# A change to a kernel

A Trainium2 kernel in Tile. Each change is traced through the code before it is run; then its result is given, and at the end why.

## The inputs

From the reference program:

~~~python
kernel_name = 'mk_sandwich_d1_jaxref_r2_b403cd'
_drawn_inputs = setup_inputs
def setup_inputs(seed: int=0):
    np.random.seed(seed)
    _w = jnp.asarray
    def _L0_attn_setup():
        import jax, jax.numpy as jnp
        import numpy as np
        H = 16
        W = 64
        NEG = -1000000000.0
        def _neighborhood(t, nb):
            tp = jnp.pad(t, ((0, 0), (W, W), (0, 0), (0, 0)))
            idx = jnp.arange(nb)[:, None] * W + jnp.arange(3 * W)[None, :]
            return tp[:, idx]
        key = jax.random.key(seed)
        k0, k1, k2 = jax.random.split(key, 3)
        B, N, C = (2, 2048, 512)
        x = jax.random.normal(k0, (B, N, C), dtype=jnp.float32)
        w_qkv = jax.random.normal(k1, (C, 3 * C), dtype=jnp.float32) * 0.02
        w_out = jax.random.normal(k2, (C, C), dtype=jnp.float32) * 0.02
        b_out = jnp.zeros((C,), dtype=jnp.float32)
        return {'x': x, 'w_qkv': w_qkv, 'w_out': w_out, 'b_out': b_out}
    _L0_attn_in = _L0_attn_setup()
    def _L0_ffn_setup():
        import jax, jax.numpy as jnp
        import numpy as np
        B, N, D = (4, 1024, 512)
        SPARSITY = 0.01
        key = jax.random.key(seed)
        k1, k2, k3 = jax.random.split(key, 3)
        x = jax.random.normal(k1, (B, N, D), dtype=jnp.float32)
        spatial = jax.random.normal(k2, (D, D), dtype=jnp.float32) * 0.02
        freq = jnp.fft.fft(spatial, axis=-1)
        k = int(D * SPARSITY)
        mag = jnp.abs(freq)
        kth = jax.lax.top_k(mag, k)[0][:, -1:]
        w_sparse = jnp.where(mag >= kth, freq, 0.0 + 0j)
        bias = jax.random.normal(k3, (D,), dtype=jnp.float32) * 0.01
        return {'x': x, 'w_freq_real': jnp.real(w_sparse).astype(jnp.float32), 'w_freq_imag': jnp.imag(w_sparse).astype(jnp.float32), 'bias': bias}
    _L0_ffn_in = _L0_ffn_setup()
    _d = {'L0_attn_x': _L0_attn_in['x'], 'L0_attn_w_qkv': _L0_attn_in['w_qkv'], 'L0_attn_w_out': _L0_attn_in['w_out'], 'L0_attn_b_out': _L0_attn_in['b_out'], 'L0_ffn_w_freq_real': _L0_ffn_in['w_freq_real'], 'L0_ffn_w_freq_imag': _L0_ffn_in['w_freq_imag'], 'L0_ffn_bias': _L0_ffn_in['bias']}
    _x0 = _d['L0_attn_x']
    _d['L0_attn_x'] = jax.random.normal(jax.random.fold_in(jax.random.key(seed), 1), (2, 8192, 512), dtype=_x0.dtype)
    del _x0
    return _d
def setup_inputs(seed=0):
    import zlib
    import numpy as np
    out = dict(_drawn_inputs(seed))
    spreads = {'L0_attn_b_out': (0.0, 0.1)}
    factors = {'L0_ffn_bias': 8.0}
    for name, (base, spread) in spreads.items():
        noise = np.random.default_rng([zlib.crc32(name.encode()), seed]).standard_normal(out[name].shape)
        drawn = base * np.exp(spread * noise) if base else spread * noise
        out[name] = jnp.asarray(drawn.astype(out[name].dtype))
    for name, factor in factors.items():
        out[name] = (out[name] * factor).astype(out[name].dtype)
    return out
~~~

## The kernel

This version passes the check below.

~~~python
import math
from collections import defaultdict
from contextlib import ExitStack
import numpy as np
import concourse.bass as bass
import concourse.tile as tile
from concourse import mybir
from concourse.masks import make_identity
from concourse._compat import with_exitstack
F32 = mybir.dt.float32
F32R = mybir.dt.float32r
AF = mybir.ActivationFunctionType
ALU = mybir.AluOpType
AX = mybir.AxisListType
P = 128
H = 16
W = 64
HALF = W // 2
EPS = 1e-5
MASKED = -1e30
LOWEST = -3e38
TB = 512
NB = TB // P
WIN = P + W
@with_exitstack
def kernel_body(
    ctx: ExitStack,
    tc: tile.TileContext,
    x: bass.AP,
    w_qkv: bass.AP,
    w_out: bass.AP,
    b_out: bass.AP,
    f_bias: bass.AP,
    xt: bass.AP,
    quads: bass.AP,
    edge_rows: bass.AP,
    edge_cols: bass.AP,
    dft: bass.AP,
    masks: bass.AP,
    fold: bass.AP,
    out: bass.AP,
):
    nc = tc.nc
    B, N, C = x.shape
    DH = C // H
    KC = C // P
    R = P // DH
    NCHUNK = N // TB
    NG = N // W
    SCALE = DH**-0.5
    K0 = NG
    BACK = P - HALF
    KW = NG + BACK + TB + HALF
    const = ctx.enter_context(tc.tile_pool(name="const", bufs=1))
    dram = ctx.enter_context(tc.tile_pool(name="dram", bufs=1, space=bass.MemoryType.DRAM))
    ident = const.tile([P, P], F32, name="ident")
    make_identity(nc, ident)
    identr = const.tile([P, P], F32R, name="identr")
    nc.vector.tensor_copy(identr, ident)
    neghalf = const.tile([P, NB], F32, name="neghalf")
    nc.gpsimd.memset(neghalf, -0.5)
    qkd = [[dram.tile([4, P, N], F32, name=f"qkd_{b}_{c}") for c in range(KC)] for b in range(B)]
    kgd = [dram.tile([KC, 2, P, NG], F32, name=f"kgd_{b}") for b in range(B)]
    vd = [dram.tile([N, C], F32, name=f"vd_{b}") for b in range(B)]
    attd = [dram.tile([KC, 2, P, N], F32, name=f"attd_{b}") for b in range(B)]
    wfd = dram.tile([C, C], F32, name="wfd")
    def passes(ps, pairs):
        terms = []
        for (wh, wl), (mh, ml) in pairs:
            terms += [(wh, mh), (wh, ml), (wl, mh)]
        for i, (w, m) in enumerate(terms):
            nc.tensor.matmul(ps, w, m, start=(i == 0), stop=(i == len(terms) - 1))
    def mean_rstd(pool, mv, n, name):
        r = pool.tile([P, NB], F32, tag="rstd", name=f"rstd_{name}", bufs=6)
        nc.gpsimd.tensor_scalar_add(r[:, :n], mv[:, :, 1], EPS)
        nc.gpsimd.tensor_tensor(r[:, :n], r[:, :n], neghalf[:, :n], ALU.pow)
        return r
    def stats(pool, mv, src, name):
        bs = pool.tile([P, 6], F32, tag="bs", name=f"bs_{name}", bufs=4)
        nc.vector.bn_stats(bs, src)
        nc.vector.bn_aggr(mv, bs)
    order = [(b, n) for b in range(B) for n in range(NCHUNK)]
    NK = len(order)
    units = [(b, n, c) for b, n in order for c in range(KC)]
    NU = len(units)
    ctx.enter_context(tc.manual_schedule())
    early = ctx.enter_context(ExitStack())
    early_ps = ctx.enter_context(ExitStack())
    ps_s = early_ps.enter_context(tc.tile_pool(name="ps_s", bufs=3, space=bass.MemoryType.PSUM))
    ks, qbufs, zd = [], [], []
    fixed, QS, MX = {}, {}, {}
    def inside(u):
        return 0 <= u < NU
    def heads(ap):
        return ap.rearrange("(r d) t -> d r t", d=DH)
    def key_query_tiles(pool, which):
        if "fold" not in fixed:
            fixed["fold"] = pool.tile([P, KW], F32, name="fold_f")
            nc.sync.dma_start(out=fixed["fold"][96:P, :], in_=fold)
        t = fixed["fold"]
        for c in which:
            k = pool.tile([P, R, KW], F32R, name=f"ks_{c}")
            q = pool.tile([P, R, TB], F32R, name=f"qs_{c}")
            nc.gpsimd.memset(q[96:P].bitcast(F32), 0.0)
            nc.vector.tensor_copy(k[96:P], t[96:P, :].unsqueeze(1).to_broadcast([P - 96, R, KW]))
            ks.append(k)
            qbufs.append(q)
    def early_tiles(kp):
        mask = fixed["mask"] = kp.tile([P, 3, WIN], F32, name="mask")
        nc.sync.dma_start(out=mask, in_=masks.rearrange("v q k -> q v k"))
        key_query_tiles(kp, (0, 1))
        zd.append(dram.tile([4, R, TB], F32, name="zd"))
        nc.sync.dma_start(out=zd[0], in_=qbufs[0][96 : 96 + 4].bitcast(F32))
    def load_unit(u, g):
        if not inside(u):
            return
        b, n, c = units[u]
        qs = QS[u] = qbufs[u % len(qbufs)]
        lo, hi = n * TB - BACK, (n + 1) * TB + HALF
        a, z = max(lo, 0), min(hi, N)
        if g == 0:
            nc.sync.dma_start(out=qs[96 : 96 + 4].bitcast(F32), in_=zd[0])
            if a > lo:
                nc.gpsimd.memset(ks[c][0:96, :, K0 : K0 + a - lo].bitcast(F32), 0.0)
            if z < hi:
                nc.gpsimd.memset(ks[c][0:96, :, K0 + z - lo : KW].bitcast(F32), 0.0)
        q, k = [(0, 2), (0, 3), (1, 2)][g]
        rows = slice(g * DH, (g + 1) * DH)
        nc.sync.dma_start(out=qs[rows].bitcast(F32), in_=heads(qkd[b][c][q, :, n * TB : (n + 1) * TB]))
        nc.sync.dma_start(
            out=ks[c][rows, :, K0 + a - lo : K0 + z - lo].bitcast(F32), in_=heads(qkd[b][c][k, :, a:z])
        )
        if n == 0:
            nc.sync.dma_start(out=ks[c][rows, :, 0:NG].bitcast(F32), in_=heads(kgd[b][c, k - 2]))
    def scores(u, i):
        b, n, c = units[u]
        j, r = divmod(i, R)
        if i == 0:
            MX[u] = fixed["wk"].tile([P, NB, 2, R], F32, tag="mx", name=f"mx_{u}", bufs=3)
        mx = MX[u]
        ps = ps_s.tile([P, NB, P], F32, tag="s", name=f"s_{u}_{i}").rearrange("p j q -> p (j q)")
        ps = ps[:, 0 : 2 * WIN].rearrange("p (i w) -> p i w", i=2)
        k = ks[c][:, r, :]
        both = bass.AP(tensor=k.tensor, offset=k.offset, ap=[k.ap[0], [K0 + W + j * P, 2], [1, WIN]])
        nc.tensor.matmul(ps, QS[u][:, r, j * P : (j + 1) * P], both, start=True, stop=True)
        nc.vector.tensor_reduce(mx[:, j, 0, r : r + 1], ps[:, 0, 0:NG], AX.X, ALU.max)
        variant = 0 if n == 0 and j == 0 else 2 if n == NCHUNK - 1 and j == NB - 1 else 1
        junk = fixed["wk"].tile([P, WIN], F32, tag="junk", name=f"junk_{u}_{i}")
        nc.vector.tensor_tensor_reduce(
            junk, ps[:, 1, :], fixed["mask"][:, variant, :], 1.0, LOWEST, ALU.add, ALU.max, mx[:, j, 1, r : r + 1]
        )
    def negate(u):
        mx = MX.pop(u)
        mm = fixed["wk"].tile([P, NB, 2, 2 * R], F32R, tag="mm", name=f"mm_{u}")
        flat = mx.rearrange("p j g r -> p j (g r)")
        nc.vector.tensor_scalar_mul(mm[:, :, 0], flat, -1.0)
        nc.vector.scalar_tensor_tensor(mm[:, :, 1], flat, -1.0, mm[:, :, 0], ALU.mult, ALU.subtract)
        MX[u] = mm
    def maxima(u):
        mm = MX.pop(u)
        pool, tag = (ps_s, "s") if u == 0 else (fixed["ps_n"], "n")
        pm = pool.tile([P, NB, P], F32, tag=tag, name=f"pm_{u}")[0 : 4 * R]
        for j in range(NB):
            nc.tensor.matmul(pm[:, j], mm[:, j].rearrange("p i k -> p (i k)"), identr, start=True, stop=True)
        mr = fixed["wk"].tile([4 * R, TB], F32R, tag="mr", name=f"mr_{u}", bufs=1)
        nc.scalar.copy(mr, pm.rearrange("k j q -> k (j q)"))
        MX[u] = mr
    def store_maxima(u):
        md = dram.tile([4 * R, TB], F32, tag="md", name=f"md_{u}", bufs=3)
        nc.sync.dma_start(out=md, in_=MX.pop(u).bitcast(F32))
        MX[u] = md
    def fold_maxima(u):
        nc.sync.dma_start(
            out=QS[u][96 : 96 + 4].bitcast(F32), in_=MX.pop(u).rearrange("(k r) t -> k r t", r=R)
        )
    with ExitStack() as cx:
        wp = cx.enter_context(tc.tile_pool(name="wp", bufs=1))
        ld = cx.enter_context(tc.tile_pool(name="ld", bufs=2))
        ps_t = cx.enter_context(tc.tile_pool(name="ps_t", bufs=1, space=bass.MemoryType.PSUM))
        ps_m = cx.enter_context(tc.tile_pool(name="ps_m", bufs=4, space=bass.MemoryType.PSUM))
        wh = wp.tile([P, KC, 3 * C], F32R, name="wh")
        wl = wp.tile([P, KC, 3 * C], F32R, name="wl")
        xs, raw, spread, xT, kgs = {}, {}, {}, {}, {}
        def load_x(k):
            if k < NK:
                b, n = order[k]
                xs[k] = ld.tile([P, NB, C], F32, tag="x", name=f"x_{k}", bufs=1)
                nc.sync.dma_start(
                    out=xs[k], in_=x[b, n * TB : (n + 1) * TB, :].rearrange("(j p) c -> p j c", p=P)
                )
        def load_xt(k):
            if k < NK:
                b, n = order[k]
                raw[k] = ld.tile([P, KC, TB], F32, tag="xt", name=f"xt_{k}")
                nc.sync.dma_start(
                    out=raw[k], in_=xt[b, :, n * TB : (n + 1) * TB].rearrange("(k p) t -> p k t", p=P)
                )
        def moments(k):
            st = {}
            def measure(j):
                if j == 0:
                    st["mv"] = ld.tile([P, NB, 2], F32, tag="mv", name=f"mv_{k}")
                stats(ld, st["mv"][:, j], xs[k][:, j], f"x{k}_{j}")
            def finish():
                load_x(k + 1)
                both = st["both"] = ld.tile([P, 2, NB], F32, tag="both", name=f"both_{k}")
                nc.gpsimd.tensor_copy(both[:, 0], st["mv"][:, :, 0])
                nc.gpsimd.tensor_scalar_add(both[:, 1], st["mv"][:, :, 1], EPS)
                nc.gpsimd.tensor_tensor(both[:, 1], both[:, 1], neghalf, ALU.pow)
            def turn():
                pt = ps_t.tile([P, P], F32, tag="t", name=f"pt_{k}")[0 : 2 * NB]
                nc.tensor.transpose(pt, st["both"].rearrange("p i j -> p (i j)"), ident)
                row = ld.tile([2 * NB, P], F32, tag="row", name=f"row_{k}")
                nc.scalar.copy(row, pt)
                rowd = st["rowd"] = dram.tile([2, TB], F32, tag="rowd", name=f"rowd_{k}", bufs=2)
                nc.sync.dma_start(out=rowd.rearrange("i (j t) -> (i j) t", t=P), in_=row)
            def fetch():
                spread[k] = ld.tile([P, 2, TB], F32, tag="spread", name=f"spread_{k}")
                nc.sync.dma_start(out=spread[k], in_=st["rowd"].partition_broadcast(P))
            return [lambda j=j: measure(j) for j in range(NB)] + [finish, turn, fetch]
        def normalize(k, kc):
            t, (mean, r) = raw[k][:, kc], (spread[k][:, i] for i in range(2))
            nc.vector.tensor_tensor(t, t, mean, ALU.subtract)
            nc.gpsimd.tensor_tensor(t, t, r, ALU.mult)
        def split_tokens(k, kc):
            if kc == 0:
                xT[k] = [ld.tile([P, KC, TB], F32R, tag=f"xT{i}", name=f"xT{i}_{k}") for i in range(2)]
            t = raw[k][:, kc]
            hi, lo = (a[:, kc] for a in xT[k])
            nc.scalar.copy(hi, t)
            nc.vector.tensor_tensor(lo, t, hi, ALU.subtract)
            if kc == KC - 1:
                load_xt(k + 2)
        second = moments(1)
        with tc.tile_pool(name="setup", bufs=1, side="right") as sp:
            HC = C // 2
            KH = HC // P
            def load(src, name):
                t = sp.tile(list(src.shape), F32, name=name)
                nc.sync.dma_start(out=t, in_=src)
                return t
            def halves(ap):
                return ap.rearrange("(t p) o -> p t o", p=P)
            def split(src, name):
                hi = sp.tile(list(src.shape), F32R, name=f"{name}_h")
                lo = sp.tile(list(src.shape), F32R, name=f"{name}_l")
                nc.scalar.copy(hi, src)
                nc.vector.tensor_tensor(lo, src, hi, ALU.subtract)
                return hi, lo
            def folded(which, ops):
                q = [load(halves(quads[which, i]), f"quad_{which}_{i}") for i in (0, 3, 1, 2)]
                first, s, d = ops
                nc.vector.tensor_tensor(q[0], q[0], q[1], first)
                nc.vector.tensor_tensor(q[2], q[2], q[3], first)
                nc.vector.tensor_tensor(q[1], q[s[0]], q[s[1]], s[2])
                nc.vector.tensor_tensor(q[3], q[d[0]], q[d[1]], d[2])
                return q[1], q[3]
            er = load(edge_rows.rearrange("(a i) o -> a i o", a=1), "er")
            ec = load(halves(edge_cols), "ec")
            a_cos, b_sin = folded(0, (ALU.add, (0, 2, ALU.add), (0, 2, ALU.subtract)))
            cos = load(halves(dft[0]), "dft_0")
            a_cos, cos = split(a_cos, "ac"), split(cos, "cos")
            a_sin, b_cos = folded(1, (ALU.subtract, (0, 2, ALU.add), (2, 0, ALU.subtract)))
            nc.vector.tensor_tensor(a_sin[0:1, 0], er[:, 0], er[:, 1], ALU.add)
            nc.vector.tensor_tensor(b_cos[:, :, 0], ec[:, :, 0], ec[:, :, 1], ALU.add)
            nc.vector.tensor_tensor(b_sin[:, :, 0], ec[:, :, 2], ec[:, :, 3], ALU.subtract)
            nc.vector.tensor_tensor(b_sin[0:1, 0], er[:, 3], er[:, 2], ALU.subtract)
            sin = load(halves(dft[1]), "dft_1")
            load_x(0)
            a_sin, sin, b_cos, b_sin = (
                split(t, name) for t, name in ((a_sin, "as"), (sin, "sin"), (b_cos, "bc"), (b_sin, "bs"))
            )
            def product(ps, terms, cols):
                passes(
                    ps,
                    [
                        ((a[0][:, k, cols], a[1][:, k, cols]), (f[0][:, k], f[1][:, k]))
                        for a, f in terms
                        for k in range(KH)
                    ],
                )
            pieces = {}
            def load_weights(i, c):
                cols = slice(i * C + c * P, i * C + (c + 1) * P)
                t = pieces[i, c] = sp.tile([P, KC, P], F32, tag="raw", name=f"w_{i}_{c}", bufs=4)
                nc.sync.dma_start(out=t, in_=w_qkv[:, cols].rearrange("(k p) o -> p k o", p=P))
            def split_weights(i, c):
                t = pieces[i, c]
                cols = slice(i * C + c * P, i * C + (c + 1) * P)
                nc.scalar.copy(wh[:, :, cols], t)
                nc.vector.tensor_tensor(wl[:, :, cols], t, wh[:, :, cols], ALU.subtract)
            parts = [(i, c) for c in range(KC) for i in range(2)] + [(2, c) for c in range(KC)]
            for i, p in enumerate(parts[:4]):
                load_weights(*p)
                if i == 1:
                    load_xt(0)
            def weights(i):
                split_weights(*parts[i])
                if i + 4 < len(parts):
                    load_weights(*parts[i + 4])
            first = moments(0)
            todo = [
                [lambda: weights(0), lambda: weights(1)],
                first[5:] + [lambda: load_xt(1)],
                [lambda: weights(2), lambda: weights(3)],
                [lambda: normalize(0, 0), lambda: normalize(0, 1), lambda: weights(4)],
                [lambda: split_tokens(0, 0), lambda: normalize(0, 2), lambda: split_tokens(0, 1), lambda: normalize(0, 3)],
                [lambda: split_tokens(0, 2), lambda: split_tokens(0, 3), lambda: weights(5), *second[:2]],
                [*second[2:5], lambda: weights(6), lambda: weights(7)],
                [lambda i=i: weights(i) for i in range(8, 12)],
            ]
            for step in first[:5]:
                step()
            sums = [sp.tile([P, KH, C], F32R, name=f"sum_{i}") for i in range(4)]
            for c in range(KH):
                cols = slice(c * P, (c + 1) * P)
                for i, terms in enumerate(([(a_cos, cos), (a_sin, sin)], [(b_cos, cos), (b_sin, sin)])):
                    pa = ps_m.tile([P, C], F32, tag="mm", name=f"pa_{c}_{i}")
                    product(pa, terms, cols)
                    hi, lo = sums[2 * i][:, c], sums[2 * i + 1][:, c]
                    nc.scalar.copy(hi, pa)
                    nc.vector.tensor_tensor(lo, pa, hi, ALU.subtract)
                    for step in todo.pop(0):
                        step()
            for d in range(KC):
                cols = slice(d * P, (d + 1) * P)
                pm = ps_m.tile([P, C], F32, tag="mm", name=f"pm_{d}")
                product(pm, [(sums[0:2], cos), (sums[2:4], sin)], cols)
                m = sp.tile([P, C], F32, tag="m", name=f"m_{d}", bufs=2)
                nc.scalar.mul(m, pm, 1.0 / C)
                nc.sync.dma_start(out=wfd[d * P : (d + 1) * P, :], in_=m)
                for step in todo.pop(0):
                    step()
        kpe = early.enter_context(tc.tile_pool(name="kpe", bufs=1, side="right"))
        fixed["wk"] = early.enter_context(tc.tile_pool(name="wke", bufs=2, side="right"))
        wk = cx.enter_context(tc.tile_pool(name="wk", bufs=2, side="right"))
        def project(k, c, st, is_k):
            b, n = order[k]
            hi, lo = xT[k]
            pp = ps_m.tile([P, TB], F32, tag="mm", name=f"pp_{k}_{c}_{is_k}")
            cols = slice(is_k * C + c * P, is_k * C + (c + 1) * P)
            passes(pp, [((wh[:, kc, cols], wl[:, kc, cols]), (hi[:, kc], lo[:, kc])) for kc in range(KC)])
            nc.scalar.copy(st[:, 2 * is_k], pp)
            nc.vector.tensor_tensor(st[:, 2 * is_k + 1], pp, st[:, 2 * is_k], ALU.subtract)
            if is_k:
                G = TB // W
                nc.gpsimd.tensor_copy(kgs[b][:, c, :, n * G : (n + 1) * G], st[:, 2:4, ::W])
                nc.sync.dma_start(
                    out=qkd[b][c][:, :, n * TB : (n + 1) * TB].rearrange("i p t -> p i t"),
                    in_=st.bitcast(F32),
                )
                if n == NCHUNK - 1:
                    nc.sync.dma_start(
                        out=kgd[b][c].rearrange("i p g -> p i g"), in_=kgs[b][:, c].bitcast(F32)
                    )
        def values(k, j):
            b, n = order[k]
            hi, lo = xT[k]
            toks = slice(j * P, (j + 1) * P)
            pv = ps_m.tile([P, C], F32, tag="mm", name=f"pv_{k}_{j}")
            passes(
                pv,
                [((hi[:, kc, toks], lo[:, kc, toks]), (wh[:, kc, 2 * C :], wl[:, kc, 2 * C :])) for kc in range(KC)],
            )
            v = wk.tile([P, C], F32, tag="v", name=f"v_{k}_{j}", bufs=4)
            if j % 2:
                nc.vector.tensor_copy(v, pv)
            else:
                nc.scalar.copy(v, pv)
            nc.sync.dma_start(out=vd[b][n * TB + j * P : n * TB + (j + 1) * P, :], in_=v)
        def beside(k):
            parts = [[] for _ in range(12)]
            if k == 0:
                for i in range(2):
                    parts[1 + i].append(second[5 + i])
            if k + 2 < NK:
                m = moments(k + 2)
                for i, at in enumerate((0, 0, 1, 1, 2, 4, 6)):
                    parts[at].append(m[i])
            if k + 1 < NK:
                for kc in range(KC):
                    parts[3 + 2 * kc].append(lambda kc=kc: normalize(k + 1, kc))
                    parts[5 + 2 * kc].append(lambda kc=kc: split_tokens(k + 1, kc))
            if k == NK - 2:
                parts[0].append(lambda: early_tiles(kpe))
                for u in range(2):
                    for g in range(3):
                        parts[5 + 3 * u + g].append(lambda u=u, g=g: load_unit(u, g))
            if k == NK - 1:
                steps = [lambda i=i: scores(0, i) for i in range(R * NB)] + [lambda: negate(0)]
                steps += [lambda i=i: scores(1, i) for i in range(3)] + [lambda: maxima(0), lambda: store_maxima(0)]
                steps += [lambda i=i: scores(1, i) for i in range(3, 11)] + [lambda: fold_maxima(0)]
                steps += [lambda i=i: scores(1, i) for i in range(11, R * NB)] + [lambda: negate(1)]
                for i, step in enumerate(steps):
                    parts[i * 12 // len(steps)].append(step)
            return parts
        for k, (b, n) in enumerate(order):
            if n == 0:
                kgs[b] = wk.tile([P, KC, 2, NG], F32R, tag="kgs", name=f"kgs_{b}")
            parts = beside(k)
            def aside():
                for step in parts.pop(0):
                    step()
            for c in range(KC):
                st = wk.tile([P, 4, TB], F32R, tag="qk", name=f"qk_{k}_{c}")
                for i in range(2):
                    aside()
                    project(k, c, st, i)
            for j in range(NB):
                aside()
                values(k, j)
    tail = ctx.enter_context(ExitStack())
    with ExitStack() as cx:
        keep = tail.enter_context(tc.tile_pool(name="keep", bufs=1))
        kp = cx.enter_context(tc.tile_pool(name="kp", bufs=1))
        wk = cx.enter_context(tc.tile_pool(name="wk2", bufs=4))
        wv = cx.enter_context(tc.tile_pool(name="wv", bufs=2))
        ps_p = cx.enter_context(tc.tile_pool(name="ps_p", bufs=2, space=bass.MemoryType.PSUM))
        ps_n = fixed["ps_n"] = cx.enter_context(tc.tile_pool(name="ps_n", bufs=2, space=bass.MemoryType.PSUM))
        ps_d = cx.enter_context(tc.tile_pool(name="ps_d", bufs=1, space=bass.MemoryType.PSUM))
        PT, VT, NUM, DEN, VG, RB = {}, {}, {}, {}, {}, {}
        key_query_tiles(kp, (2, 3))
        for g in range(3):
            load_unit(2, g)
        ones = keep.tile([P, 8, DH], F32, name="ones")
        nc.gpsimd.memset(ones, 0.0)
        for j in range(8):
            nc.gpsimd.memset(ones[:, j, j : j + 1], 1.0)
        def load_near(b, n):
            vh = wv.tile([P, C], F32, tag="vh", name=f"vh_{b}_{n}")
            if n == 0:
                nc.gpsimd.memset(vh[0:BACK], 0.0)
                nc.sync.dma_start(out=vh[BACK:P], in_=vd[b][0:HALF, :])
                VG[b] = wv.tile([NG, C], F32, tag="vg", name=f"vg_{b}")
                nc.sync.dma_start(out=VG[b], in_=vd[b].rearrange("(g w) c -> g w c", w=W)[:, 0, :])
            else:
                nc.sync.dma_start(out=vh, in_=vd[b][n * TB - BACK : n * TB + HALF, :])
            vt = wv.tile([P, NB, C], F32, tag="vt", name=f"vt_{b}_{n}")
            VT[b, n] = (vt, vh)
        def load_values(b, n, m):
            vt = VT[b, n][0]
            t0 = n * TB + HALF + m * P
            whole = min(2, (N - t0) // P)
            nc.sync.dma_start(
                out=vt[:, m : m + whole],
                in_=vd[b][t0 : t0 + whole * P, :].rearrange("(m p) c -> p m c", p=P),
            )
            if whole < 2:
                nc.gpsimd.memset(vt[P - HALF :, m + whole], 0.0)
                nc.sync.dma_start(out=vt[0 : P - HALF, m + whole], in_=vd[b][t0 + whole * P :, :])
        class Softmax:
            def __init__(self, u):
                self.u = u
                self.b, self.n, self.c = units[u]
                self.g, self.l = [None, None], [None, None]
                PT[u] = self
            def exp(self, dst, src):
                nc.scalar.activation(dst, src, AF.Exp, scale=SCALE)
            def product(self, ps, r, lo, m, q0, w):
                nc.tensor.matmul(
                    ps, ks[self.c][:, r, lo : lo + m], QS[self.u][:, r, q0 : q0 + w], start=True, stop=True
                )
            def local(self, ps, r, m, q0, w):
                self.product(ps, r, K0 + (m + 1) * P, P, q0, w)
            def glob(self, r):
                pair, i = divmod(r, 2)
                if i == 0:
                    self.g[pair] = wk.tile([NG, 2, TB], F32, tag="ptg", name=f"ptg_{self.u}_{pair}", bufs=4)
                ps = ps_p.tile([P, TB], F32, tag="p", name=f"pg_{self.u}_{r}")
                self.product(ps[0:NG], r, 0, NG, 0, TB)
                self.exp(self.g[pair][:, i], ps[0:NG])
            def first(self, r):
                pair, i = divmod(r, 2)
                if i == 0:
                    self.l[pair] = wk.tile([P, 2, 4 * WIN], F32, tag="ptl", name=f"ptl_{self.u}_{pair}", bufs=4)
                l = self.l[pair][:, i]
                ps = ps_p.tile([P, TB], F32, tag="p", name=f"pa_{self.u}_{r}")
                self.local(ps[:, 0:WIN], r, 0, 0, WIN)
                self.local(ps[:, WIN : 2 * WIN], r, 1, P, WIN)
                self.local(ps[:, 2 * WIN :], r, 3, 3 * P, P)
                self.exp(l[:, W : W + 2 * WIN], ps[:, 0 : 2 * WIN])
                self.exp(l[:, W + 3 * WIN :], ps[:, 2 * WIN :])
            def second(self, pair):
                pl = self.l[pair]
                ps = ps_p.tile([P, TB], F32, tag="p", name=f"pb_{self.u}_{pair}")
                for i in range(2):
                    self.local(ps[:, i * WIN : (i + 1) * WIN], 2 * pair + i, 2, 2 * P, WIN)
                for i in range(2):
                    self.local(ps[:, 2 * WIN + i * W : 2 * WIN + (i + 1) * W], 2 * pair + i, -1, 0, W)
                self.exp(
                    pl[:, :, W + 2 * WIN : W + 3 * WIN], ps[:, 0 : 2 * WIN].rearrange("p (i w) -> p i w", i=2)
                )
                self.exp(pl[:, :, 0:W], ps[:, 2 * WIN :].rearrange("p (i w) -> p i w", i=2))
            def select(self, pair):
                pl = self.l[pair].rearrange("p i w -> p (i w)")
                def part(at, w):
                    return bass.AP(tensor=pl.tensor, offset=pl.offset + at, ap=[pl.ap[0], [WIN, 8], [1, w]])
                def keep(at, w, step, base):
                    nc.gpsimd.affine_select(
                        part(at, w), part(at, w), [[0, 8], [step, w]], ALU.is_ge, 0.0, base=base, channel_multiplier=-step
                    )
                keep(W, P, 1, -1)
                keep(P, W, -1, 0)
                keep(0, W, -1, -W)
                if self.n == 0:
                    nc.gpsimd.memset(self.l[pair][0:BACK, :, 0:W], 0.0)
                if self.n == NCHUNK - 1:
                    nc.gpsimd.memset(self.l[pair][P - HALF :, :, W + 3 * WIN :], 0.0)
            def add(self, ps, fn, start):
                for r in range(R):
                    at, lhsT, rhs = fn(r)
                    dst = ps[r * DH : (r + 1) * DH, at]
                    if len(rhs.shape) == 3:
                        dst = dst.rearrange("p (m w) -> p m w", w=P)[:, :, 0 : rhs.shape[2]]
                    nc.tensor.matmul(dst, lhsT, rhs, start=start, stop=True, skip_group_check=True)
            def head(self, r):
                return slice((self.c * R + r) * DH, (self.c * R + r + 1) * DH)
            def num_g(self):
                NUM[self.u] = keep.tile([P, 2, TB], F32, tag="num", name=f"num_{self.u}", bufs=8)
                ps = ps_n.tile([P, TB], F32, tag="n", name=f"ng_{self.u}")
                vg = VG[self.b]
                self.add(ps, lambda r: (slice(0, TB), vg[:, self.head(r)], self.g[r // 2][:, r % 2]), True)
                nc.scalar.copy(NUM[self.u][:, 0], ps)
            def den_g(self):
                if self.c == 0:
                    DEN[self.b, self.n] = ps_d.tile([P, TB], F32, tag="d", name=f"den_{self.b}_{self.n}")
                self.add(
                    DEN[self.b, self.n],
                    lambda r: (slice(0, TB), ones[0:NG, 2 * self.c], self.g[r // 2][:, r % 2]),
                    self.c == 0,
                )
            def num_l(self, m):
                if m < 0:
                    self.nl = ps_n.tile([P, TB], F32, tag="n", name=f"nl_{self.u}")
                vt, vh = VT[self.b, self.n]
                v = vh if m < 0 else vt[:, m]
                at, src = max(m, 0) * P, W + m * WIN
                w = W if m < 0 else P if m == NB - 1 else WIN
                src = 0 if m < 0 else src
                self.add(
                    self.nl,
                    lambda r: (slice(at, at + w), v[:, self.head(r)], self.l[r // 2][:, r % 2, src : src + w]),
                    m < 0,
                )
                if m == NB - 1:
                    nc.scalar.copy(NUM[self.u][:, 1], self.nl)
            def den_l(self, late):
                first, w = (0, W) if late else (W, P)
                def of(r):
                    l = self.l[r // 2][:, r % 2]
                    return (
                        slice(0, TB),
                        ones[:, 2 * self.c + 1],
                        bass.AP(tensor=l.tensor, offset=l.offset + first, ap=[l.ap[0], [WIN, NB], [1, w]]),
                    )
                self.add(DEN[self.b, self.n], of, False)
        def den_copy(b, n):
            ds = keep.tile([P, TB], F32, tag="ds", name=f"ds_{b}_{n}", bufs=1)
            nc.scalar.copy(ds, DEN.pop((b, n)))
            RB[b, n] = ds
        def den_store(b, n):
            ds = RB[b, n]
            dd = RB[b, n] = dram.tile([R * 8, TB], F32, tag="dd", name=f"dd_{b}_{n}", bufs=2)
            for r in range(R):
                nc.sync.dma_start(out=dd[r * 8 : (r + 1) * 8, :], in_=ds[r * DH : r * DH + 8, :])
        def den_load(b, n):
            dd = RB[b, n]
            dc = RB[b, n] = keep.tile([P, R * 8 * TB // P], F32, tag="dc", name=f"dc_{b}_{n}", bufs=1)
            nc.sync.dma_start(out=dc, in_=dd.rearrange("k (a t) -> (k a) t", t=dc.shape[1]))
        def den_invert(b, n):
            dc = RB[b, n]
            rc = RB[b, n] = keep.tile(list(dc.shape), F32, tag="rc", name=f"rc_{b}_{n}", bufs=1)
            nc.vector.reciprocal(rc, dc)
        def rec_store(b, n):
            rc = RB[b, n]
            rd = dram.tile([R * 8, TB], F32, tag="rd", name=f"rd_{b}_{n}", bufs=2)
            nc.sync.dma_start(out=rd.rearrange("k (a t) -> (k a) t", t=rc.shape[1]), in_=rc)
            rb = keep.tile([P, 8, TB], F32, tag="rb", name=f"rb_{b}_{n}", bufs=1)
            RB[b, n] = (rd, rb)
        def rec_spread(b, n, r):
            rd, rb = RB[b, n]
            nc.sync.dma_start(
                out=rb[r * DH : (r + 1) * DH], in_=rd[r * 8 : (r + 1) * 8, :].partition_broadcast(DH)
            )
        def combine(u, g):
            b, n, c = units[u]
            num, rb = NUM[u], RB[b, n][1]
            eng = nc.vector if g else nc.gpsimd
            eng.tensor_tensor(num[:, g], num[:, g], rb[:, 2 * c + g], ALU.mult)
            if g == 1:
                nc.gpsimd.tensor_tensor(num[:, 1], num[:, 0], num[:, 1], ALU.add)
        def split(u, part):
            hi, lo = (NUM[u][:, i].bitcast(F32R) for i in range(2))
            if part == 0:
                nc.scalar.copy(hi, NUM[u][:, 1])
            else:
                nc.vector.tensor_tensor(lo, NUM[u][:, 1], hi, ALU.subtract)
        def store(u):
            b, n, c = units[u]
            nc.sync.dma_start(
                out=attd[b][c, :, :, n * TB : (n + 1) * TB].rearrange("i p t -> p i t"), in_=NUM.pop(u)
            )
        PLAN = """
            S S g0 ng
            S S mx a0 dg
            S S g1 a1 n- n0
            S S b0 n1
            S S g2 a2 n2
            S S g3 n3 dl
            S S a3 b1
            S S de
        """
        FIRST = """
            g0
            a0 g1
            mx a1 b0
            S S g2
            S S S S a2
            S S S S g3
            S S S S a3
            S S b1
        """
        FINAL = [(0, combine, 0), (1, combine, 1), (4, split, 0), (6, split, 1), (7, store)]
        FIRST_AT = 3
        plan, at_first = ([line.split() for line in p.strip().splitlines()] for p in (PLAN, FIRST))
        later = defaultdict(list)
        load_near(*units[0][0:2])
        for m in (0, 2):
            load_values(*units[0][0:2], m)
        for s in range(NU + 1):
            ops = {}
            if inside(s + 2):
                it = iter(range(R * NB))
                ops["S"] = lambda: scores(s + 2, next(it))
            if inside(s + 1):
                ops["mx"] = lambda: maxima(s + 1)
            if inside(s):
                e = Softmax(s)
                for r in range(R):
                    ops[f"g{r}"] = lambda r=r: e.glob(r)
                    ops[f"a{r}"] = lambda r=r: e.first(r)
                for pair in range(R // 2):
                    ops[f"b{pair}"] = lambda pair=pair: (e.second(pair), e.select(pair))
            if inside(s - 1):
                v = PT.pop(s - 1)
                ops |= {"ng": v.num_g, "dg": v.den_g, "n-": lambda: v.num_l(-1)}
                for m in range(NB):
                    ops[f"n{m}"] = lambda m=m: v.num_l(m)
                ops |= {"dl": lambda: v.den_l(True), "de": lambda: v.den_l(False)}
            also = later.pop(s, []) if s < NU - 1 else []
            also += [(g, lambda g=g: load_unit(s + 3, g)) for g in range(3)]
            if inside(s + 1):
                also += [(2, lambda: store_maxima(s + 1)), (4, lambda: fold_maxima(s + 1))]
                b, n, c = units[s + 1]
                if c == 0:
                    also.append((3, lambda b=b, n=n: load_near(b, n)))
                    also += [(5 + m, lambda b=b, n=n, m=m: load_values(b, n, m)) for m in (0, 2)]
            for i, line in enumerate(plan if s else at_first):
                for op in line:
                    if op in ops:
                        ops[op]()
                for at, fn, *_ in also:
                    if at == i:
                        fn()
            if inside(s + 2):
                negate(s + 2)
            if inside(s - 1) and units[s - 1][2] == KC - 1:
                b, n, c = units[s - 1]
                for slot, at, fn, *args in (
                    (1, 0, den_copy),
                    (1, 1, den_store),
                    (1, 4, den_load),
                    (1, 7, den_invert),
                    (2, 1, rec_store),
                    (2, 4, rec_spread, 0),
                    (2, 5, rec_spread, 1),
                    (2, 6, rec_spread, 2),
                    (2, 7, rec_spread, 3),
                ):
                    if s == NU and fn is den_copy:
                        den_copy(b, n)
                    else:
                        later[s + slot].append((at, lambda fn=fn, args=(b, n, *args): fn(*args)))
                for i in range(KC):
                    for at, fn, *args in FINAL:
                        slot, at = divmod(FIRST_AT * (i == 0) + at, len(plan))
                        u = s - KC + i
                        step = (at, lambda fn=fn, u=u, args=args: fn(u, *args), fn is combine and s < NU)
                        later[s + 3 + i + slot].append(step)
        rest = []
        for s in sorted(later):
            for _, fn, *now in sorted(later[s], key=lambda e: e[0]):
                if now == [True]:
                    fn()
                else:
                    rest.append(fn)
    early_ps.close()
    early.close()
    with ExitStack() as cx:
        kp = cx.enter_context(tc.tile_pool(name="kp3", bufs=1, side="right"))
        la = cx.enter_context(tc.tile_pool(name="la3", bufs=3))
        ld = cx.enter_context(tc.tile_pool(name="ld3", bufs=3))
        wk = cx.enter_context(tc.tile_pool(name="wk3", bufs=2))
        ps_o = cx.enter_context(tc.tile_pool(name="ps_o", bufs=3, space=bass.MemoryType.PSUM))
        ps_t = cx.enter_context(tc.tile_pool(name="ps_t3", bufs=2, space=bass.MemoryType.PSUM))
        ps_f = cx.enter_context(tc.tile_pool(name="ps_f", bufs=3, space=bass.MemoryType.PSUM))
        ah, xs = {}, {}
        def load_att(k):
            if k < NK:
                assert k < NK - 1 or not rest
                b, n = order[k]
                ah[k] = la.tile([P, KC, 2, TB], F32R, tag="att", name=f"att_{k}")
                nc.sync.dma_start(
                    out=ah[k].rearrange("p c i t -> p (c i) t").bitcast(F32),
                    in_=attd[b][:, :, :, n * TB : (n + 1) * TB].rearrange("c i p t -> p (c i) t"),
                )
        def load_x3(k):
            if k < len(order):
                b, n = order[k]
                xs[k] = ld.tile([P, NB, C], F32, tag="x", name=f"x3_{k}")
                nc.sync.dma_start(
                    out=xs[k], in_=x[b, n * TB : (n + 1) * TB, :].rearrange("(j p) c -> p j c", p=P)
                )
        def weights(src, name):
            t = kp.tile([P, KC, C], F32, name=f"{name}_f")
            nc.sync.dma_start(out=t, in_=src.rearrange("(k p) c -> p k c", p=P))
            hi = kp.tile([P, KC, C], F32R, name=f"{name}_h")
            lo = kp.tile([P, KC, C], F32R, name=f"{name}_l")
            def split():
                nc.scalar.copy(hi, t)
                nc.vector.tensor_tensor(lo, t, hi, ALU.subtract)
            return hi, lo, split
        wo = weights(w_out, "wo")
        load_att(0)
        wf = weights(wfd, "wf")
        bo = kp.tile([P, C], F32, name="bo")
        bf = kp.tile([P, C], F32, name="bf")
        nc.sync.dma_start(out=bo, in_=b_out.partition_broadcast(P))
        nc.sync.dma_start(out=bf, in_=f_bias.partition_broadcast(P))
        load_att(1)
        for k in range(3):
            load_x3(k)
        class Block:
            def __init__(self, k, j):
                self.k, self.j, self.name = k, j, f"{k}_{j}"
            def small(self, what, shape):
                return wk.tile([P, *shape], F32, tag=what[:2], name=f"{what}_{self.name}", bufs=8)
            def moments(self, src, which):
                mv = self.small(f"mv{which}", [1, 2])
                stats(wk, mv[:, 0, :], src, f"{which}{self.name}")
                return mv[:, 0, 0:1], mean_rstd(wk, mv, 1, f"{which}{self.name}")[:, 0:1]
            def shift(self, mean, r, which):
                sh = self.small(f"sh{which}", [1])
                nc.gpsimd.tensor_scalar(sh, mean, r, -1.0, ALU.mult, ALU.mult)
                return sh
            def project(self):
                att = ah[self.k]
                toks = slice(self.j * P, (self.j + 1) * P)
                self.po = ps_o.tile([P, C], F32, tag="o", name=f"po_{self.name}")
                passes(
                    self.po, [((att[:, c, 0, toks], att[:, c, 1, toks]), (wo[0][:, c], wo[1][:, c])) for c in range(KC)]
                )
            def aside(self):
                if self.j == 0:
                    load_att(self.k + 2)
                if self.k > 0 and rest:
                    rest.pop(0)()
            def first(self):
                self.t = wk.tile([P, C], F32, tag="t", name=f"t_{self.name}", bufs=3)
                nc.vector.tensor_tensor(self.t, self.po, bo, ALU.add)
                self.m1, self.r1 = self.moments(self.t, "a")
                self.s1 = self.shift(self.m1, self.r1, "a")
            def residual(self):
                self.x1 = xs[self.k][:, self.j, :]
                nc.vector.scalar_tensor_tensor(self.x1, self.t, self.r1, self.x1, ALU.mult, ALU.add)
                self.m2, self.r2 = self.moments(self.x1, "b")
                self.s2 = self.shift(self.m2, self.r2, "b")
            def normalize(self):
                self.xn = wk.tile([P, C], F32, tag="xn", name=f"xn3_{self.name}", bufs=3)
                nc.scalar.activation(self.xn, self.x1, AF.Identity, bias=self.s2, scale=self.r2)
            def transpose(self):
                pt = ps_t.tile([P, KC, P], F32, tag="t", name=f"pt3_{self.name}")
                for kc in range(KC):
                    nc.tensor.transpose(pt[:, kc, :], self.xn[:, kc * P : (kc + 1) * P], ident)
                hi = wk.tile([P, KC, P], F32R, tag="xh", name=f"xh_{self.name}")
                lo = wk.tile([P, KC, P], F32R, tag="xl", name=f"xl_{self.name}")
                nc.scalar.copy(hi, pt)
                nc.vector.tensor_tensor(lo, pt, hi, ALU.subtract)
                self.xT = (hi, lo)
            def ffn(self):
                hi, lo = self.xT
                self.pf = ps_f.tile([P, C], F32, tag="f", name=f"pf_{self.name}")
                passes(self.pf, [((hi[:, c], lo[:, c]), (wf[0][:, c], wf[1][:, c])) for c in range(KC)])
            def last(self):
                self.t2 = wk.tile([P, C], F32, tag="t2", name=f"t2_{self.name}", bufs=3)
                nc.vector.tensor_tensor(self.t2, self.pf, bf, ALU.add)
                m3, self.r3 = self.moments(self.t2, "c")
                s3 = self.shift(m3, self.r3, "c")
                self.s3 = self.small("sumc", [1])
                nc.gpsimd.tensor_tensor(self.s3, s3, self.s1, ALU.add)
            def finish(self):
                b, n = order[self.k]
                nc.scalar.activation(self.t2, self.t2, AF.Identity, bias=self.s3, scale=self.r3)
                nc.gpsimd.tensor_tensor(self.x1, self.x1, self.t2, ALU.add)
                if self.j == NB - 1:
                    nc.sync.dma_start(
                        out=out[b, n * TB : (n + 1) * TB, :].rearrange("(j p) c -> p j c", p=P),
                        in_=xs.pop(self.k),
                    )
                    load_x3(self.k + 3)
        blocks = [Block(k, j) for k in range(len(order)) for j in range(NB)]
        def of(i):
            return blocks[i] if 0 <= i < len(blocks) else None
        wo[2]()
        wf[2]()
        load_att(2)
        for i in range(len(blocks) + 6):
            for back, steps in (
                (3, ("transpose",)),
                (0, ("aside",)),
                (2, ("normalize",)),
                (5, ("finish",)),
                (0, ("project",)),
                (1, ("residual",)),
                (4, ("last",)),
                (3, ("ffn",)),
                (0, ("first",)),
            ):
                blk = of(i - back)
                for step in steps if blk else ():
                    getattr(blk, step)()
_INS = [
    "L0_attn_x",
    "L0_attn_w_qkv",
    "L0_attn_w_out",
    "L0_attn_b_out",
    "L0_ffn_bias",
]
def _folds(re, im):
    n = re.shape[0]
    h = n // 2
    to = slice(n - 1, h, -1)
    quads = np.zeros((2, 4, h, h), re.dtype)
    rows = np.zeros((4, h), re.dtype)
    cols = np.zeros((h, 4), re.dtype)
    for i, w in enumerate((re, im)):
        quads[i, 0] = w[:h, :h]
        quads[i, 1, :, 1:] = w[:h, to]
        quads[i, 2, 1:, :] = w[to, :h]
        quads[i, 3, 1:, 1:] = w[to, to]
        rows[2 * i] = w[h, :h]
        rows[2 * i + 1, 1:] = w[h, to]
        cols[:, 2 * i] = w[:h, h]
        cols[1:, 2 * i + 1] = w[to, h]
    rows[2, 0] = 0
    rows[3, 0] = re[h, h]
    return quads, rows, cols
def _dft(n):
    turn = np.outer(np.arange(n // 2 + 1), np.arange(n)) % n * (2.0 * math.pi / n)
    cos, sin = np.cos(turn), np.sin(turn)
    sin[0] = cos[-1]
    return np.stack([cos[:-1], sin[:-1]]).astype(np.float32)
def _masks():
    q = np.arange(P)[:, None]
    k = np.arange(WIN)[None, :]
    inside = (k >= q) & (k < q + W)
    seen = np.stack([inside & (k >= HALF), inside, inside & (k < P + HALF)])
    return np.where(seen, 0.0, MASKED).astype(np.float32)
def _fold(ng):
    f = np.zeros((P - 96, ng + P + TB), np.float32)
    f[0:4:2, :ng] = 1.0
    f[1:4:2, ng:] = 1.0
    return f
def kernel(**inputs):
    import concourse.bacc as bacc
    from concourse.bass_utils import run_bass_kernel_spmd
    nc = bacc.Bacc("TRN2", target_bir_lowering=False, num_devices=1)
    given = {name: np.ascontiguousarray(inputs[name]) for name in _INS}
    _, N, C = given["L0_attn_x"].shape
    given["xt"] = np.ascontiguousarray(given["L0_attn_x"].transpose(0, 2, 1))
    folds = _folds(np.asarray(inputs["L0_ffn_w_freq_real"]), np.asarray(inputs["L0_ffn_w_freq_imag"]))
    given |= dict(zip(("quads", "rows", "cols"), folds))
    given |= {"dft": _dft(C), "masks": _masks(), "fold": _fold(N // W)}
    arrays, args = {}, []
    for name, a in given.items():
        arrays[f"in_{name}_dram"] = a
        args.append(
            nc.dram_tensor(f"in_{name}_dram", a.shape, mybir.dt.from_np(a.dtype), kind="ExternalInput").ap()
        )
    shape = given["L0_attn_x"].shape
    args.append(nc.dram_tensor("out_0_dram", shape, F32, kind="ExternalOutput").ap())
    with tile.TileContext(nc) as tc:
        kernel_body(tc, *args)
    r = run_bass_kernel_spmd(nc, [arrays], core_ids=[0])
    return r.results[0]["out_0_dram"]
~~~

## The check

Each version is built for the chip and then run in the instruction-level simulator with its race detector on. The run must end, and the outputs must be finite and agree with the reference within bounds. A version can fail by a data race, a semaphore race, a deadlock, NaN or inf, wrong values, a read of memory that it has not written, or a refusal by the build. The simulator fills memory that was never written with NaN and refuses most reads of bytes that still belong to an earlier tile. Tile gives a tile its slot at its first write; tiles of one tag take their slots in the order in which the code first writes them, while other ready work may be reordered; a deadlock over slots is found when the kernel is built. The race detector takes semaphore waits and drains, with what follows from them, as order. Queue order serves between TensorE's matmuls and transposes, except in the row-tile case below; on another engine it does not order a compute instruction's write after an earlier compute instruction's read, whatever the distance. It also counts as data races, when nothing orders them, two engines on one PSUM bank and 32-partition quadrant, reads included; two matmuls from different row tiles of one tiling mode into one bank and quadrant; and two Pool instructions in which different Q7 cores both read or both write the same 16 partitions, the cores being counted from each operand's start partition. A wait on an engine's compute instruction covers its earlier compute instructions. Most reads of SBUF or PSUM bytes last written under another tensor's name are refused, padding included.

## Change 1, to the kernel above

~~~diff
--- before.py
+++ after.py
@@ -647,7 +647,7 @@
                 for m in range(NB):
                     ops[f"n{m}"] = lambda m=m: v.num_l(m)
                 ops |= {"dl": lambda: v.den_l(True), "de": lambda: v.den_l(False)}
-            also = later.pop(s, []) if s < NU - 1 else []
+            also = later.pop(s, []) if s < NU else []
             also += [(g, lambda g=g: load_unit(s + 3, g)) for g in range(3)]
             if inside(s + 1):
                 also += [(2, lambda: store_maxima(s + 1)), (4, lambda: fold_maxima(s + 1))]
~~~

### Trace

1. The single hunk changes the guard on `also = later.pop(s, [])` from `s < NU - 1` to `s < NU`. With NCHUNK = 16, NK = 32 and NU = 128, only trip s = 127 differs: `later[127]` now runs inside the loop and no longer goes to the drain after it. This touches tags `num` and `rb`, the dict `RB` and the list `rest`.

2. Contents of `later[127]`. The filling block runs when `units[s - 1][2] == KC - 1`, so at s = 4, 8, …, 124, 128.
At s = 124 (chunk b=1, n=14, units 120..123):
- The den steps go to `later[125]` and the rec steps to `later[126]`.
- The FINAL steps go to `later[127 + i + slot]`. For i = 0 the offsets are 3+0, 3+1, 3+4, 3+6 and 3+7, taken through `divmod(.., 8)`.
- That gives slot 0 with at = 3 (combine g=0), 4 (combine g=1) and 7 (split part 0), and slot 1 with at = 1 (split part 1) and 2 (store).
So `later[127]` holds `combine(120,0)`, `combine(120,1)` and `split(120,0)`. The s = 128 block writes keys 129 and above, so `ds`, `dd`, `dc`, `rc` and `d` are not moved.

3. Before the change. The drain ran the two combines at once, since their flag `fn is combine and s < NU` is True for s = 124, and put `split(120,0)` first in `rest`. After the change all three run in trip 127 at plan lines 3, 4 and 7. The tuples unpack through `for at, fn, *_ in also`. Middle trip for comparison: s = 120 fills `later[123]` with the same three steps for unit 116, popped at s = 123.

4. Are the inputs of combine ready? `combine` reads `NUM[120]` and `RB[1,14][1]`.
- `NUM[120][:,0]` is written by `num_g` and `[:,1]` by `num_l(3)`, both in trip 121.
- `rec_store` at trip 126 line 1 sets `RB[b, n] = (rd, rb)`. `rec_spread` r = 0..3 at lines 4..7 writes `rb[r*DH:(r+1)*DH]`, which covers all 128 partitions.
Every write is traced before trip 127, and the context is a Tile one, so the waits follow from those accesses.

5. Slots. The three steps allocate nothing.
- `rb` has `bufs=1`. The next `rb` (1,15) is first written by a `rec_spread` in `rest`. The readers of `rb` (1,14) are the combines of units 120..123, and those for 121..123 still run in the drain as `now == [True]`.
- `num` has `bufs=8`. Unit 127 is first written in trip 128 and takes the slot of unit 119. The store of 119 (s = 120, i = 3) sits in `later[126]` at line 7, popped in both versions.

6. Order of `split(120,0)` then `split(120,1)`. Part 0 writes `hi` from `NUM[u][:,1]` on ScalarE after `combine` g=1 at line 4. Part 1 and the store remain in `later[128]`, which is not popped because 128 < 128 is false. They go to `rest` and are traced later, so the order holds.

7. `rest` shrinks by one. Is any timing in phase 3 tied to its length?
- One entry is popped per `aside` for k > 0. Block index i = 4k + j, so pop number p happens at i = 3 + p.
- `rest` sorted by key: 128 gives split1(120) at 1, store(120) at 2, split0(121) at 4, split1(121) at 6, store(121) at 7. Key 129 gives three entries for unit 122 and three den steps. Key 130 gives three for unit 123 and five rec steps.
- The s = 128 block adds 20 FINAL steps over keys 131..134, with combine not immediate.
- Total: 5 + 6 + 8 + 20 = 39 now, 40 before.
- The last pop is at i = 42, in k = 10. `load_att(30)` is called at k = 28 and `load_att(31)` at k = 29, where `assert k < NK - 1 or not rest` holds. All `attd[1]` stores for n = 14 and 15 precede those loads.

8. Order inside `rest`. Removing the head shifts every entry by one and leaves the relative order unchanged. The chain den_store, den_load, den_invert, rec_store, rec_spread, combine for (1,15) is intact. `den_copy(1,15)` is still called directly at s = 128.

9. Neighbours on the engines in trip 127. There are no scores (`inside(129)` is false) and no `mx`.
- GpSimd: `combine(120,0)` on `num[:,0]` follows `select(0)`, which works on `ptl`, at line 3. At line 4 the add reads `num[:,0]`. The operands of this multiply and this add are 128-partition operands starting at partition 0, so between these two each Q7 core stays on its own 16 partitions.
- The add's read after the VectorE multiply on `num[:,1]` is a tracked dependency on the same tile.
- The ScalarE copy at line 7 is SBUF to SBUF and adds no PSUM access.
- The pool `keep` belongs to `tail` and is open throughout.

10. Weighing. No new tile, operand or shape appears, and the three moved steps keep their producers ahead of them and their consumers behind. The riskiest moved access is `combine(120, g)` reading `rb[:, 0:2]`. It is closed by the four `rec_spread` entries `(2, 4..7, rec_spread, r)` traced in trip 126. The version is expected to pass.

Verdict before the run: it passes the check (chance of passing: 93 in 100).

### Result

The version passed the check.

## Why change 1 passed

A near version deadlocked:

~~~text
DeadlockException: Deadlock detected!
Tile num_127_35561 (needed by I-35567, InstTensorCopy from kernel.py::523) is waiting for a slot of tag 'num' of pool 'keep' (bufs=8); all of that tag's slots are held by num_119_34059, num_120_34268, num_121_34489, num_122_34705, num_123_34920, num_124_35132, num_125_35336, num_126_35462.
Tile att_3_35837 (needed by I-35838, InstDMACopy from kernel.py::713) is waiting for a slot of tag 'att' of pool 'la3' (bufs=3); all of that tag's slots are held by att_0_35650, att_1_35660, att_2_35674.
If the tiles on a line above must be live at the same time, raise bufs= for their tag or give some of them another tag.
[cut]
~~~

From that version to this one:

~~~diff
--- before.py
+++ after.py
@@ -621,5 +621,5 @@
             S S b1
         """
-        FINAL = [(0, combine, 0), (1, combine, 1), (6, split, 0), (8, split, 1), (9, store)]
+        FINAL = [(0, combine, 0), (1, combine, 1), (4, split, 0), (6, split, 1), (7, store)]
         FIRST_AT = 3
         plan, at_first = ([line.split() for line in p.strip().splitlines()] for p in (PLAN, FIRST))
@@ -648,5 +648,5 @@
                     ops[f"n{m}"] = lambda m=m: v.num_l(m)
                 ops |= {"dl": lambda: v.den_l(True), "de": lambda: v.den_l(False)}
-            also = later.pop(s, []) if s < NU - 1 else []
+            also = later.pop(s, []) if s < NU else []
             also += [(g, lambda g=g: load_unit(s + 3, g)) for g in range(3)]
             if inside(s + 1):
~~~

The tight spot is tag `num`, `bufs=8`. `NUM[127]` is first written by `num_g` in trip 128, so `num_119` must be released by steps that do not wait behind that write; here they are traced earlier. That comes from Tile's slot allocation together with `tc.manual_schedule()`, which makes each engine issue its instructions in the order written; the message shows which tiles hold the slots.

Unit 119 is i = 3 of the s = 120 block. Here `(7, store)` gives `divmod(7, 8)` = (0, 7), so key 126, which the loop pops.

The near version has `(8, split, 1), (9, store)`. These give slot 1 and key 127, which `s < NU - 1` leaves unpopped. Neither step is a `combine`, so both go to `rest`, first popped at k = 1 after `load_att(3)`. The message agrees: `num_127` waits while `num_119` to `num_126` hold all eight slots. The `att_3` wait is likely a consequence: `att_0` is freed by `project`, whose weight split queues behind the stalled copy. That deadlock is found at build time and gives no program.

The kernel before the change had the same guard and was protected by `(7, store)`. The guard `s < NU` would also run key 127 in the loop before `num_127` is written; that pairing with the late `FINAL` is not run.

The moved `combine(120, g)` reads `rb`, written by four `rec_spread` steps in trip 126.

On a chip. No chip run of this version is shown, and a pass in the simulator leaves that open.

The trace in hindsight. The forecast was right. Steps 2, 4 and 5 decided it: `later[127]` holds only `combine(120,0)`, `combine(120,1)` and `split(120,0)`, their inputs are traced in trips 121 and 126, and the store of unit 119 lies in key 126. The recount of `rest` gives 5 + 6 + 8 + 20 = 39, with the last pop at i = 42, k = 10. The near version's message confirms step 5's pairing of unit 127 with unit 119. Steps 4 and 9 relied on Tile adding waits from traced accesses; the pass settles that for the simulator only.

To carry over. When a change moves the trip at which deferred steps run, or the guard that drains them, compute the key of the last access to each tile of a full tag. Check that it is traced before the first write of the tile that needs its slot, above all in the last trips.
